# Three-deep shared-FFN pipeline after the expert blocks, with a reworked final summation and layer-norm tail

A Trainium2 kernel in raw Bass, reviewed for correctness before it was run.

## The reference

~~~python
import numpy as np
import jax
import jax.numpy as jnp
def _softmax(x, axis=-1):
    return jax.nn.softmax(x, axis=axis)
def _gelu(x):
    return jax.nn.gelu(x, approximate=True)
def _silu(x):
    return jax.nn.silu(x)
def _sigmoid(x):
    return jax.nn.sigmoid(x)
def _layernorm(x, axis=-1, eps=1e-05):
    m = jnp.mean(x, axis=axis, keepdims=True)
    v = jnp.var(x, axis=axis, keepdims=True)
    return (x - m) / jnp.sqrt(v + eps)
def _scatter_add(tgt, idx, src, axis=0):
    return tgt.at[idx].add(src)
def _segment_sum(src, seg, n):
    return jax.ops.segment_sum(src, seg, n)
kernel_name = 'mk_seq_postln_d1_jaxref_r8_d91f28'
def setup_inputs(seed: int=0):
    np.random.seed(seed)
    _w = jnp.asarray
    def _L0_attn_setup():
        import jax, jax.numpy as jnp
        import numpy as np
        HIDDEN = 256
        HEADS = 16
        HEAD_DIM = HIDDEN // HEADS
        NEG = -10000000000.0
        key = jax.random.key(seed)
        k1, k2, k3 = jax.random.split(key, 3)
        x = jax.random.normal(k1, (2, 256, HIDDEN), dtype=jnp.float32)
        w_qkv = jax.random.normal(k2, (HIDDEN, 3 * HIDDEN), dtype=jnp.float32) / np.sqrt(HIDDEN)
        w_out = jax.random.normal(k3, (HIDDEN, HIDDEN), dtype=jnp.float32) / np.sqrt(HIDDEN)
        return {'x': x, 'w_qkv': w_qkv, 'w_out': w_out}
    _L0_attn_in = _L0_attn_setup()
    def _L0_ffn_setup():
        import jax, jax.numpy as jnp
        import numpy as np
        E = 16
        D = 256
        H = 176
        HS = 2 * 176
        TOP_K = 6
        ROUTE_SCALE = 1.0
        key = jax.random.key(seed)
        ks = jax.random.split(key, 16)
        s = 0.02
        return {'x': jax.random.normal(ks[0], (4, 128, D), dtype=jnp.float32), 'gate_w': jax.random.normal(ks[1], (E, D), dtype=jnp.float32) * s, 'gate_b': jax.random.normal(ks[2], (E,), dtype=jnp.float32) * s, 'w1': jax.random.normal(ks[3], (E, H, D), dtype=jnp.float32) * s, 'b1': jax.random.normal(ks[4], (E, H), dtype=jnp.float32) * s, 'w2': jax.random.normal(ks[5], (E, D, H), dtype=jnp.float32) * s, 'b2': jax.random.normal(ks[6], (E, D), dtype=jnp.float32) * s, 'w3': jax.random.normal(ks[7], (E, H, D), dtype=jnp.float32) * s, 'b3': jax.random.normal(ks[8], (E, H), dtype=jnp.float32) * s, 'ws1': jax.random.normal(ks[9], (HS, D), dtype=jnp.float32) * s, 'bs1': jax.random.normal(ks[10], (HS,), dtype=jnp.float32) * s, 'ws2': jax.random.normal(ks[11], (D, HS), dtype=jnp.float32) * s, 'bs2': jax.random.normal(ks[12], (D,), dtype=jnp.float32) * s, 'ws3': jax.random.normal(ks[13], (HS, D), dtype=jnp.float32) * s, 'bs3': jax.random.normal(ks[14], (HS,), dtype=jnp.float32) * s}
    _L0_ffn_in = _L0_ffn_setup()
    _d = {'L0_attn_x': _L0_attn_in['x'], 'L0_attn_w_qkv': _L0_attn_in['w_qkv'], 'L0_attn_w_out': _L0_attn_in['w_out'], 'L0_ffn_gate_w': _L0_ffn_in['gate_w'], 'L0_ffn_gate_b': _L0_ffn_in['gate_b'], 'L0_ffn_w1': _L0_ffn_in['w1'], 'L0_ffn_b1': _L0_ffn_in['b1'], 'L0_ffn_w2': _L0_ffn_in['w2'], 'L0_ffn_b2': _L0_ffn_in['b2'], 'L0_ffn_w3': _L0_ffn_in['w3'], 'L0_ffn_b3': _L0_ffn_in['b3'], 'L0_ffn_ws1': _L0_ffn_in['ws1'], 'L0_ffn_bs1': _L0_ffn_in['bs1'], 'L0_ffn_ws2': _L0_ffn_in['ws2'], 'L0_ffn_bs2': _L0_ffn_in['bs2'], 'L0_ffn_ws3': _L0_ffn_in['ws3'], 'L0_ffn_bs3': _L0_ffn_in['bs3']}
    _x0 = _d['L0_attn_x']
    _d['L0_attn_x'] = jax.random.normal(jax.random.fold_in(jax.random.key(seed), 1), (8, 512, 256), dtype=_x0.dtype)
    del _x0
    return _d
def reference(L0_attn_x, L0_attn_w_qkv, L0_attn_w_out, L0_ffn_gate_w, L0_ffn_gate_b, L0_ffn_w1, L0_ffn_b1, L0_ffn_w2, L0_ffn_b2, L0_ffn_w3, L0_ffn_b3, L0_ffn_ws1, L0_ffn_bs1, L0_ffn_ws2, L0_ffn_bs2, L0_ffn_ws3, L0_ffn_bs3):
    def _L0_attn_ref(x, w_qkv, w_out):
        import jax, jax.numpy as jnp
        import numpy as np
        HIDDEN = 256
        HEADS = 16
        HEAD_DIM = HIDDEN // HEADS
        NEG = -10000000000.0
        b, s, _ = x.shape
        qkv = x @ w_qkv
        qkv = qkv.reshape(b, s, 3, HEADS, HEAD_DIM)
        q, k, v = (qkv[:, :, 0], qkv[:, :, 1], qkv[:, :, 2])
        scale = jnp.sqrt(jnp.float32(HEAD_DIM)).astype(x.dtype)
        q = q / scale
        scores = jnp.einsum('bqhd,bkhd->bhqk', q, k)
        causal_mask = jnp.arange(s)[:, None] >= jnp.arange(s)[None, :]
        scores = jnp.where(causal_mask[None, None], scores, NEG)
        attn = jax.nn.softmax(scores, axis=-1)
        out = jnp.einsum('bhqk,bkhd->bqhd', attn, v).reshape(b, s, HIDDEN)
        return out @ w_out
    def _L0_ffn_ref(x, gate_w, gate_b, w1, b1, w2, b2, w3, b3, ws1, bs1, ws2, bs2, ws3, bs3):
        import jax, jax.numpy as jnp
        import numpy as np
        E = 16
        D = 256
        H = 176
        HS = 2 * 176
        TOP_K = 6
        ROUTE_SCALE = 1.0
        shape = x.shape
        xf = x.reshape(-1, shape[-1])
        scores = xf @ gate_w.T
        probs = jax.nn.softmax(scores.astype(jnp.float32), axis=-1)
        biased = probs + gate_b
        _, idx = jax.lax.top_k(biased, TOP_K)
        weights = jnp.take_along_axis(probs, idx, axis=1) * ROUTE_SCALE
        weights = weights.astype(x.dtype)
        onehot = jax.nn.one_hot(idx, E, dtype=weights.dtype)
        cw = jnp.einsum('tk,tke->te', weights, onehot)
        def expert_step(y, params):
            W1, B1, W2, B2, W3, B3, c = params
            h = jax.nn.silu(xf @ W1.T + B1) * (xf @ W3.T + B3)
            out = h @ W2.T + B2
            return (y + c[:, None] * out, None)
        y0 = jnp.zeros_like(xf)
        y, _ = jax.lax.scan(expert_step, y0, (w1, b1, w2, b2, w3, b3, cw.T))
        z = jax.nn.silu(xf @ ws1.T + bs1) * (xf @ ws3.T + bs3) @ ws2.T + bs2
        return (y + z).reshape(shape)
    x = L0_attn_x
    x = _layernorm(x + _L0_attn_ref(x, L0_attn_w_qkv, L0_attn_w_out), axis=-1)
    x = _layernorm(x + _L0_ffn_ref(x, L0_ffn_gate_w, L0_ffn_gate_b, L0_ffn_w1, L0_ffn_b1, L0_ffn_w2, L0_ffn_b2, L0_ffn_w3, L0_ffn_b3, L0_ffn_ws1, L0_ffn_bs1, L0_ffn_ws2, L0_ffn_bs2, L0_ffn_ws3, L0_ffn_bs3), axis=-1)
    return x
_drawn_inputs = setup_inputs
def setup_inputs(seed=0):
    import zlib
    import numpy as np
    out = dict(_drawn_inputs(seed))
    spreads = {}
    factors = {'L0_ffn_gate_w': 8.0,
     'L0_ffn_gate_b': 8.0,
     'L0_ffn_w1': 8.0,
     'L0_ffn_b1': 8.0,
     'L0_ffn_w2': 8.0,
     'L0_ffn_b2': 26.424,
     'L0_ffn_w3': 8.0,
     'L0_ffn_b3': 8.0,
     'L0_ffn_ws1': 2.863,
     'L0_ffn_bs1': 23.304,
     'L0_ffn_ws2': 2.816,
     'L0_ffn_bs2': 14.499,
     'L0_ffn_ws3': 2.832,
     'L0_ffn_bs3': 25.831}
    for name, (base, spread) in spreads.items():
        noise = np.random.default_rng([zlib.crc32(name.encode()), seed]).standard_normal(out[name].shape)
        drawn = base * np.exp(spread * noise) if base else spread * noise
        out[name] = jnp.asarray(drawn.astype(out[name].dtype))
    for name, factor in factors.items():
        out[name] = (out[name] * factor).astype(out[name].dtype)
    return out
~~~

## The kernel before

This version passed the check below.

Parts that the change does not touch are left out, as marked.

~~~python
from contextlib import ExitStack
import numpy as np
import concourse.bass as bass
from concourse import mybir
P = 128
B, S, D = 8, 512, 256
HEADS, HD = 16, 16
E, H, HS, TOP_K = 16, 176, 352, 6
KD = D // P
QT = S // P
GH = 4
NG = HEADS // GH
SUBS = 8
STACK = 6 * HD
SHIFT_ROWS = 3
Q_BLOCKS = (0, 0, 0, 1, 1, 2)
K_BLOCKS = (0, 1, 2, 0, 1, 0)
FILLS = 11
T_ALL = B * S
PAY = 276
ID_COL = D + E
CAP = T_ALL + P
UNUSED_ROW = E * CAP
PAD_RUNS = 16
BLOCKS = 207
UNROLL = 12
SUMS = 3
LAST_BLOCKS = BLOCKS % UNROLL
HR = H - P
PACK = 64
HB = 2 * P
UP, W2_AT = 2 * H, 4 * H
W_COLS = W2_AT + 2 * D
W_E = 2 * W_COLS
BIAS_ROWS = 96
ST = 3
HALF = 2
HT_TOK = HALF * P
HALVES = T_ALL // HT_TOK
HC1 = 10
DEEP = 3
PART_ROOM = 13
T1 = ST * HC1
T_SH = ST * HALVES
EPS = 1e-5
MASKED = -1e30
TAKEN = -3.0e38
TWO_ONES = float(np.array([0x3F803F80], np.uint32).view(np.float32)[0])
ABOVE_ALL = 3.3e38
PROB_FILLS = [(kt, (2 * pair + i,)) for kt in (0, 1) for pair in range(2) for i in range(2)] + [
    (kt, (2 * pair, 2 * pair + 1)) for kt in (2, 3) for pair in range(2)]
PROB_FILLS_OF_SUB = [(0, 1), (2, 3), (4, 5), (6, 7), (8,), (9,), (10,), (11,)]
SF = len(PROB_FILLS)
ST_BANKS, SM_BANKS = 2, 3
assert SF % ST_BANKS == 0
SCORE_FILLS = (
    [(3, (h,)) for h in range(4)] + [(2, (h,)) for h in range(4)] + [(1, (0, 1)), (1, (2, 3)), (0, (0, 1, 2, 3))]
)
FILLS_OF_SUB = [
# ... lines 60 to 64 left out
MISC = {
# ... lines 66 to 70 left out
REST_AT = {(0, 2): 0, (0, 3): 1, (0, 6): 2, (0, 7): 3}
PARTS_AT = {(0, 3): 0, (0, 4): 1, (0, 7): 2, (1, 0): 3}
SUM_AT = {(1, 4): 0, (1, 6): 1}
STATS_AT = {(1, 5): 0, (1, 6): 1}
INVERSE_AT = (1, 7)
NORMALIZE_AT = {(2, 1): 0, (2, 2): 1}
ROUTE_AT = {(3, 1): 0, (3, 2): 1, (3, 4): 2, (3, 5): 3, (3, 6): 4}
SOFTMAX_AT = (3, 2)
SHIFT_AT = {(0, 3): 0, (0, 5): 1, (1, 3): 0, (1, 4): 1, (2, 2): 0, (2, 3): 1, (3, 1): 0, (3, 3): 1}
SPLIT_X_AT, LOW_X_AT = (3, 1), (3, 3)
ATTEND_AT = {1: 1, 2: 2, 3: 3}
READ_AT, ROWS_AT, RECIP_AT, NORM_AT, ATTEND_FIRST_AT = 3, 5, 5, 6, 7
PE_ORDER = [
# ... lines 84 to 88 left out
MAXIMA_AHEAD = [
# ... lines 90 to 94 left out
PROBS_AHEAD = [
# ... lines 96 to 100 left out
NEXT_BATCH = ("q0", "k0", "q1", "k1", "v0", "v1")
QK = NEXT_BATCH[:4]
BATCH_BEFORE = ("t0", "t1", "p0", "p1", "x0", "x1", "r", "d")
K_BY_ACT = 1
PROLOGUE = ["q0", "k0", "q1", "k1", "v0", "v1", "m"]
EPILOGUE = list(BATCH_BEFORE)
WARM_UP, KEEP_WARM = 16, 8
WARM_FOR_STAGE, WARM_FOR_SCORES = 4, 1
SCATTERS_AT = {(0, 1): 1, (0, 4): 1, (0, 6): 1}
# ... lines 110 to 112 left out
SCATTERS_LAST = {(0, s): 1 for s in (1, 2, 3, 4, 5, 6)}
# ... lines 114 to 116 left out
RANK_AT = (0, 0)
SPLIT_BIAS_AT = {(1 + n // 4, 2 * (n % 4)): n for n in range(8)}
ROWS_TILE = 1
FIRST_W_AT = {(0, 4): 0, (1, 0): 1, (1, 4): 2, (2, 0): 3, (2, 6): 4, (3, 2): 5}
EPILOGUE_AT = {2: ("t0", "t1"), 4: ("p0", "p1"), 7: ("x0", "x1"), 9: ("r",), 11: ("d",)}
NORMALIZE_TILE, SOFTMAX_TILE, STORE_X1_TILE, RANK_TILE = 6, 10, 9, 11
SCATTERS_UP_TO_INVERSE = 9
TABLE_TILES = (12, 13, 15)
PADS_FROM = 14
SCATTERS_FROM = 12
W_ITEMS = ST + E
W_ORDER = (0, 1, 14, 2, 3, 4, 5, 6, 7, 8, 9, 10, 11, 12, 13, 15)
W_ITEM_AT = {2: 6, 3: 7, 6: 8, 9: 9, 12: 10, 14: 11, 17: 12, 18: 13, 20: 14}
W_LOAD_AT = {13: 12, 15: 13, 17: 14}
W_FRONT, W_ON_SP = max(W_ITEM_AT.values()) + 1, min(W_LOAD_AT.values())
LATE_W = W_ITEMS - W_FRONT
LATE_TURNS, END_TURNS, PE_TURNS = 4, 1, 2
LATE_FROM = (0, 19, 28, 37)
LATE_W_AT = {LATE_FROM[m] + 4 + half: (m, half) for m in range(LATE_W) for half in range(2)}
LATE_LOAD_AT = {LATE_FROM[m] + half: (m, half) for m in range(LATE_W) for half in range(2)}
LATE_CHECK = 4
ON_PE = UNROLL * PE_TURNS
BIAS_LOADS = 16
BIAS_LOAD_AT = {n + 3: n for n in range(BIAS_LOADS)}
END_LOADS = BLOCKS - LAST_BLOCKS - END_TURNS * UNROLL
END_LOAD_AT = {END_LOADS + n: n for n in range(ST + 1)}
END_SPLIT_AT = {END_LOADS + 7 + 2 * i: i for i in range(ST)}
assert END_LOADS >= 4 * (T_ALL // P)
assert (W_ORDER[W_FRONT - ST] - (E - TOP_K)) * T_ALL >= P * (ON_PE + LATE_CHECK)
assert all((e - (E - TOP_K)) * T_ALL >= P * (UNROLL * LATE_TURNS + LATE_CHECK) for e in W_ORDER[W_FRONT - ST + 1:])
AFTER_SCORES, AFTER_ATTEND, AFTER_ROUTER, AFTER_RANK, AFTER_TABLES, AFTER_SCATTER = 2, 5, 9, 12, 13, 15
FINAL_ORDER = (0, 1, 2, 3, 10, 4, 5, 11, 6, 7, 12, 8, 9, 13, 14, 15)
FINAL_FIRST = 2
FINAL_GROUPS = ((0, 4), (4, 8), (8, 12), (12, 14), (14, 16))
NORMALIZED_BEHIND = 6
FINAL_FROM, DVE_LOW_UP_TO = T1 + 6, T1 + 9
SPLIT_FIRST_X1_AT = (3, 4)
CLEARED, CONSTS = 11, 14
Y_PIECES = B - 1
Y_ROWS = P * -(-(T_ALL + P) // (P * Y_PIECES))
GAP, GAP2 = 352, 3672
def fills_of(g, s):
    done = sum(FILLS_OF_SUB[g][:s])
# ... lines 160 to 167 left out
MISC_FIRST = [k for k in MISC if has(0, k[0], MISC[k])]
def fill_of(n, b=1):
    return n % 2, (b - 1) * (len(MISC) // 2) + (n + 1) // 2
def fill_no(b, key):
    if isinstance(b, int) and b == 0:
        return fill_of(len(PROLOGUE) + MISC_FIRST.index(key) + 1)
    keys = list(MISC)
    if isinstance(b, int) and b == B - 1:
        keys = [k for k in keys if has(b, k[0], MISC[k])]
    return fill_of(len(PROLOGUE) + len(MISC_FIRST) + keys.index(key) + 1, b)
FILLS_BEFORE_EPILOGUE = (
# ... lines 179 to 183 left out
def postln_layer(nc, xT, x, wqk, wv, wo, gw, gb, ws, we, be, b13, b2s, out):
    fp32, f32r, bf16 = mybir.dt.float32, mybir.dt.float32r, mybir.dt.bfloat16
    i32, u32 = mybir.dt.int32, mybir.dt.uint32
    ALU, ACT, AX = mybir.AluOpType, mybir.ActivationFunctionType, mybir.AxisListType
# ... lines 188 to 190 left out
    def sem(name):
        return ctx.enter_context(nc.semaphore(name))
    def sb(name, shape, dt=fp32, where=ctx):
        return where.enter_context(nc.sbuf_tensor(name, shape, dt))
    def sa(name, shape, dt=fp32):
        return sb(name, shape, dt, phase_a)
    with ctx:
        x1_d = nc.dram_tensor("x1_d", (T_ALL + P, D), fp32).ap()
        z_d = nc.dram_tensor("z_d", (T_ALL + P, D), fp32).ap()
        y_d = nc.dram_tensor("y_d", (T_ALL + P, D), fp32).ap()
        x1T_d = nc.dram_tensor("x1T_d", (B, P, KD, S), fp32).ap()
        xs_d = nc.dram_tensor("xs_d", (E * CAP + P, PAY), fp32).ap()
        pads_d = nc.dram_tensor("pads_d", (P, PAY), fp32).ap()
# ... lines 204 to 226 left out
        XT = [sa(f"xT_{n}", [P, KD, S], f32r) for n in ("hi", "lo")]
        WQK = [sa(f"wqk_{n}", [P, KD, 4, P], f32r) for n in ("hi", "lo")]
        WV = [sa(f"wv_{n}", [P, KD, D], f32r) for n in ("hi", "lo")]
# ... lines 230 to 242 left out
        WO = [sa(f"wo_{n}", [P, KD, D], f32r) for n in ("hi", "lo")]
        GW = sa("gw_hi_lo", [P, KD, 2 * E], f32r)
# ... lines 245 to 300 left out
        W = [w_shared[:, :, n] for n in range(2)]
# ... lines 302 to 308 left out
        sb("front_room", [P, PART_ROOM * W_E + W_COLS], where=phase_d)
        hidden.append(sb("hidden2", [P, HT_TOK], where=phase_d))
        h_hi.append(sb("h_hi2", [P, HT_TOK], f32r, phase_d))
        h_lo.append(sb("h_lo2", [P, HT_TOK], f32r, phase_d))
        phase_d.close()
        w_all = sb("we_hi_lo", [P, E, 2, W_COLS], f32r, phase_b)
# ... lines 315 to 318 left out
        W_END = [w_end[:, :, n] for n in range(2)]
        X1T_END = [X1T[0], sb("x1T_end", [P, 2, KD, HT_TOK], f32r)]
        x1T_late = [sb(f"x1T_late{n}", [P, KD, HT_TOK]) for n in range(HALVES - HC1 - 1)]
        fin_x = [sb(f"fin_x{n}", [P, HALF, D]) for n in range(HALVES)]
        fin_z = [sb(f"fin_z{n}", [P, HALF, D]) for n in range(HALVES)]
        fin_y = [sb(f"fin_y{n}", [P, HALF, D]) for n in range(HALVES)]
        fin_stats = sb("fin_stats", [P, HALVES, HALF, 6])
        fin_mv = sb("fin_mv", [P, HALVES, HALF, 2])
        fin_var = sb("fin_var", [P, HALVES, HALF])
        fin_rstd = sb("fin_rstd", [P, HALVES, HALF])
        fin_shift = sb("fin_shift", [P, HALVES, HALF])
        psum = ctx.enter_context(nc.psum_tensor("psum", [P, 8, S], fp32))
        st = [psum[:, n, :] for n in range(ST_BANKS)]
        sm = [psum[:, n, :] for n in (2, 4, 5)]
        ov = psum[:, 6, :]
        shared = [psum[:, n, :] for n in (3, 7)]
        shared_late = [psum[:, n, :] for n in (6, 7)]
        PROLOGUE_BANKS = [psum[:, n, :] for n in (2, 0, 1, 3, 6, 7)]
        uv_ps = [psum[:, n, :] for n in range(DEEP)]
        y_ps = [psum[:, 4 + n, :] for n in range(2)]
        late_ps = [psum[:, n, :] for n in (5, 4, 2, 3, 6, 7)]
# ... lines 340 to 451 left out
        LAST = B - 1
        STEPS_R = 11
        STORED = 32
        SCATTERS = QT * TOP_K
        TABLE_STEPS = 11
        RANKED = 3
# ... lines 458 to 472 left out
        def split_x1_of(T):
            return T // ST + 1 if T % ST == 1 and T // ST + 1 < HALVES else None
        def tokens_of(rows, t):
            return rows[t * S:t * S + S].rearrange("(q p) d -> p q d", p=P)
        def settle(eng, passed):
# ... lines 478 to 480 left out
        def by_blocks(eng, body):
# ... lines 482 to 485 left out
            for turn in range(BLOCKS // UNROLL - END_TURNS, BLOCKS // UNROLL):
                body(UNROLL * turn, False, False)
            body(BLOCKS - LAST_BLOCKS, False, True)
        def adds_by_turns(eng, body):
            a_turn = 16 * (UNROLL // SUMS)
            for turn in range(LATE_TURNS):
                body(UNROLL * turn, a_turn * turn, turn == 0, False)
            with eng.Fori(0, BLOCKS // UNROLL - LATE_TURNS - END_TURNS) as turn:
                body(UNROLL * turn + LATE_TURNS * UNROLL, a_turn * turn + a_turn * LATE_TURNS, False, False)
            for turn in range(BLOCKS // UNROLL - END_TURNS, BLOCKS // UNROLL):
                body(UNROLL * turn, a_turn * turn, False, False)
            body(BLOCKS - LAST_BLOCKS, a_turn * (BLOCKS // UNROLL), False, True)
        def blocks_of(last):
            return LAST_BLOCKS if last else UNROLL
        def deep_of(T):
            return T % DEEP if T < T1 else bank_of(T)
        def bank_of(T):
            return (T + (T >= T1)) % 2
        def sum_of(hc):
            return y_ps[hc % 2] if hc < HC1 else late_ps[hc - HC1]
        def unit_rows(i, q):
            return fin_x[i][:, q, :] if i < HC1 else sum_of(i)[:, q * D:q * D + D]
        def units_before(m, late):
            return sum((i >= HC1) == late for i in FINAL_ORDER[:m])
        @block.sync
        def _(sp):
# ... lines 512 to 539 left out
            def set_third_sum(piece):
                rows = y_d[Y_ROWS * piece:min(Y_ROWS * piece + Y_ROWS, T_ALL + P)]
                sp.dma_start(rows.rearrange("(q p) d -> p q d", p=P),
                             pad_block[:, 0:D].unsqueeze(1).to_broadcast([P, rows.shape[0] // P, D])).then_inc(y_set, 16)
            def iteration(b, par):
                last = isinstance(b, int) and b == LAST
# ... lines 546 to 624 left out
            def load_blocks(j0, first, last):
# ... lines 626 to 635 left out
                for k in range(blocks_of(last)):
                    if not (first and k < 4):
                        sp.wait_ge(xt_full, j0 + (k - 3))
                        sp.wait_ge(xb_used, j0 + (k - 3))
                    sp.dma_start(xb[k % 4][:], xs_d[bass.ds(rows[k], P), :]).then_inc(xb_loaded[k % 4], 16)
            def load_final(i, src, dst):
                sp.dma_start(dst[i][:], rows_of(src, i)).then_inc((fin_third_loaded if src is y_d else fin_loaded)[i], 16)
            def store_final(k):
                i = FINAL_ORDER[k]
                sp.wait_ge(fin_done, k + 1)
                sp.dma_start(rows_of(out, i), fin_x[i][:]).then_inc(out_stored, 16)
            table = tables[:].rearrange("o q j -> o (q j)")
            sp.sem_inc(x1_stored, STORED)
# ... lines 649 to 682 left out
            for k in range(HALVES):
                store_final(k)
            sp.wait_ge(out_stored, 16 * HALVES)
        @block.tensor
        def _(pe):
# ... lines 688 to 698 left out
            def scores_for_max(G, par, g, f):
# ... lines 700 to 713 left out
                nc.tensor.matmul(diagonal, ident_bf[:], causal[:].unsqueeze(1).to_broadcast([P, n_heads, P]),
                                 start=False, stop=True, skip_group_check=True).then_inc(sm_full, 1)
            def scores(G, par, g, s):
                for f in PROB_FILLS_OF_SUB[s]:
# ... lines 718 to 818 left out
            def iteration(b, par):
                whole = isinstance(b, int)
                for g in range(NG):
                    G = 4 * b + g
# ... lines 823 to 860 left out
            for G in range(2):
                for f in range(FILLS):
                    scores_for_max(G, 0, G, f)
                    if (G, f) == (1, 1):
                        for bank in range(2):
                            pe.wait_ge(misc_free[bank], 3)
                        transpose_max(*fill(fill_of(len(PROLOGUE))), 0, 0)
            pe.wait_ge(ones_set, 2)
            pe.wait_ge(w_lo_done, 4)
            for b in range(B):
                iteration(b, b % 2)
            def epilogue(t):
                if t == 0:
                    for kt in (1, 2, 3):
                        attend(NG * B - 1, LAST % 2, NG - 1, kt)
                if t == ROWS_TILE:
                    transpose_out(NG * B - 1)
                for stage in EPILOGUE_AT.get(t, ()):
                    misc_stage(B, 0, stage, fill(epilogue_fill(stage), shared_late), LAST % 2)
            def shared_up(T):
                t, hc, n = T % ST, T // ST, deep_of(T)
                if T < ST:
                    pe.wait_ge(wt_lo, t + 1)
                if T1 <= T < T1 + ST:
                    pe.wait_ge(end_lo, t + 1)
                if t == 0:
                    pe.wait_ge(x1T_lo_done, hc + 1)
                if T in (T1, T1 + 1):
                    pe.wait_ge(hb_done, BLOCKS - 1 + T - T1)
                elif T >= T1:
                    pe.wait_ge(hidden_done, T - 1)
                elif T >= DEEP:
                    pe.wait_ge(hidden_done, T - DEEP + 1)
                src = x1T_at(hc)
                for i in range(2):
                    last = three_pass(uv_ps[n][:, i * HT_TOK:(i + 1) * HT_TOK],
                                      lambda a, k: weights_at(T)[a][:, t, 2 * i + k, :],
                                      lambda b, k: src[:, b, k, :])
                last.then_inc(uv_tile_full, 1)
            def shared_down(T):
                t, hc, n = T % ST, T // ST, deep_of(T)
                pe.wait_ge(h_lo_done, T + 1)
                if t == 0 and hc in (HC1, HC1 + 1):
                    pe.wait_ge(y_out, BLOCKS - 1 + hc - HC1)
                elif t == 0 and 2 <= hc < HC1:
                    pe.wait_ge(z_done, hc - 1)
                for j in range(HALF):
                    for m, (a, b) in enumerate(PARTS3):
                        last = nc.tensor.matmul(
                            sum_of(hc)[:, j * D:j * D + D], (h_hi, h_lo)[a][n][:, j * P:j * P + P],
                            weights_at(T)[b][:, t, 4:6, :].rearrange("p d n -> p (d n)"),
                            start=t == 0 and j == 0 and m == 0, stop=hc < HC1 and t == ST - 1 and m == 2, skip_group_check=True)
                last.then_inc(down_done, 1)
            def add_sums(m):
                i = FINAL_ORDER[m]
                pe.wait_ge(fin_third_loaded[i], 16)
                pe.wait_ge(fin_loaded[i], 32)
                for q in range(HALF):
                    for n, rows in enumerate((fin_x, fin_z, fin_y)):
                        last = nc.tensor.matmul(sum_of(i)[:, q * D:q * D + D], ident[:], rows[i][:, q, :], start=False,
                                                stop=n == 2, skip_group_check=True)
                last.then_inc(fin_banked, 1)
            def block_tables():
                pe.wait_ge(table_step, TABLE_STEPS)
                nc.tensor.transpose(tables_ps[0:4, 0:P], of_block[:], ident[:])
                for q in range(2):
                    last = nc.tensor.matmul(tables_ps[:, P + q * P:2 * P + q * P],
                                            expert_of[:, q:q + 1].to_broadcast([P, P]), ident[:], start=True, stop=True)
                last.then_inc(blocks_full, 1)
            def x_rows(j0, k):
# ... lines 931 to 934 left out
            def block_up(j0, k, e, at, first):
                uv = uv_ps[k % 2][:, 0:UP]
                if not (first and k < 2):
                    pe.wait_ge(hb_done, j0 + (k - 1))
# ... lines 939 to 942 left out
                else:
                    nc.tensor.matmul(uv, one_expert[:, bass.ds(e, 1)].to_broadcast([BIAS_ROWS, P]), bias_parts[:],
                                     start=True, stop=False)
                for d in range(KD):
                    for a, b in PARTS3:
# ... lines 948 to 1016 left out
            for T in range(T1):
                shared_up(T)
                if T >= DEEP:
                    shared_down(T - DEEP)
                epilogue(T)
                if T == TABLE_TILES[2]:
                    block_tables()
            for T in range(T1 - DEEP, T1):
                shared_down(T)
            expert_nos = tables[:, 2:4, :].rearrange("o q j -> o (q j)")
            pe.wait_ge(bias_step, 8)
# ... lines 1028 to 1034 left out
            earlier = [nc.snap(r, min_val=0, max_val=W_E * (E - 1)) for r in two_before]
            end, k = BLOCKS - LAST_BLOCKS, LAST_BLOCKS - 1
            shared_up(T1)
            block_hT(end, k, False)
            block_down(end, k - 1, earlier[0], False)
            shared_up(T1 + 1)
            block_down(end, k, earlier[1], False)
            for T in range(T1 + 2, T_SH):
                shared_up(T)
                shared_down(T - 2)
                m = T - FINAL_FROM
                if m >= 0 and FINAL_ORDER[m] >= HC1:
                    add_sums(m)
            shared_down(T_SH - 2)
            shared_down(T_SH - 1)
            for m in range(T_SH - FINAL_FROM, HALVES):
                if FINAL_ORDER[m] >= HC1:
                    add_sums(m)
        @block.scalar
        def _(act):
            def copy(dst, src, scale=1.0):
                return nc.scalar.activation(dst, src, ACT.Copy, scale=scale)
            def probabilities(G, fills):
                for f in fills:
                    kt, heads = PROB_FILLS[f]
                    n, width = len(heads), S - kt * P
                    act.wait_ge(st_full, SF * G + (f + 1))
                    if not (isinstance(G, int) and G == 0):
# ... lines 1063 to 1086 left out
            def misc_stage(b, g, stage, no, misc=None):
# ... lines 1088 to 1108 left out
                elif stage == "m":
                    G = 4 * b + (g + 1)
# ... lines 1111 to 1143 left out
            def iteration(b, par):
                whole = isinstance(b, int)
                for g in range(NG):
                    G = 4 * b + g
# ... lines 1148 to 1172 left out
            copy(GW[:, :, 0:E], gw_raw[:]).then_inc(w_hi_done, 1)
            for n, stage in enumerate(PROLOGUE[:-1]):
                misc_stage(-1, 0, stage, fill_of(n + 1), PROLOGUE_BANKS[n])
                if n == K_BY_ACT:
                    bank, count = fill_of(n + 1)
                    act.wait_ge(misc_free[bank], count)
                    for j in range(len(K_BLOCKS)):
                        if K_BLOCKS[j] == 0:
                            act.dma_start(stack_k[0][j:STACK:STACK // HD, 0:HEADS // 2, :],
                                          parts[1][0][:, 0, :]).then_inc(stack_loaded[0], 16)
            split_x(1)
            misc_stage(-1, 3, "m", fill_of(len(PROLOGUE)))
            act.wait_ge(w_lo_done, 4)
            for b in range(B):
                iteration(b, b % 2)
            def epilogue(t):
                if t == ROWS_TILE - 1:
                    read_attn(NG * B - 1)
                for stage in EPILOGUE_AT.get(t, ()):
                    no = epilogue_fill(stage)
                    misc_stage(B, 0, stage, no, shared_late[no[0]])
            def silu(T):
                n = deep_of(T)
                act.wait_ge(uv_tile_full, T + 1)
                if T >= T1:
                    act.wait_ge(h_lo_done, T - 1)
                elif T >= DEEP:
                    act.wait_ge(h_lo_done, T - DEEP + 1)
                nc.scalar.activation(hidden[n][:], uv_ps[n][:, 0:HT_TOK], ACT.Silu,
                                     bias=bias[:, 0, T % ST:T % ST + 1]).then_inc(gated_done, 1)
            def high(T):
                act.wait_ge(hidden_done, T + 1)
                if T >= T1:
                    act.wait_ge(down_done, T - 1)
                elif T >= DEEP:
                    act.wait_ge(down_done, T - DEEP + 1)
                copy(h_hi[deep_of(T)][:], hidden[deep_of(T)][:]).then_inc(h_hi_done, 1)
            def high_x(j0, k, early):
                act.wait_ge(xt_full, j0 + (k + 1))
                if not (early and k < 2):
                    act.wait_ge(uv_full, j0 + (k - 1))
                copy(xb_hi[k % 2][:], xt_ps[k % 2][:, 0:D].rearrange("p (d t) -> p d t", d=KD)).then_inc(x_hi_done, 1)
            def high_h(j0, k, early):
                act.wait_ge(ht_full, j0 + (k + 1))
# ... lines 1217 to 1219 left out
            def block_silu(j0, k, early):
                act.wait_ge(uv_full, j0 + (k + 1))
                if not (early and k < 2):
                    act.wait_ge(ht_full, j0 + (k - 1))
                nc.scalar.activation(hb[k % 2][:, 0:H], uv_ps[k % 2][:, 0:H], ACT.Silu).then_inc(silu_done, 1)
            def seed_biases(j0, k, e):
                act.wait_ge(hb_done, j0 + (k + 1))
                copy(uv_ps[k % 2][:, 0:UP], bias_tab[:, bass.ds(e * UP, UP)]).then_inc(seeded, 1)
            def split_end_w(i):
                act.wait_ge(end_loaded, 16 * ST)
# ... lines 1230 to 1242 left out
            def load_late_w(m, half):
                if m == 0:
                    act.wait_ge(down_done, T1)
                else:
                    act.wait_ge(late_w_lo, 2 * m)
                cols = late_cols(half)
                act.dma_start(late_raw[:, cols], we[W_ORDER[W_FRONT - ST + m], :, cols]).then_inc(late_w_loaded[half], 16)
            def load_biases(n):
                rows = be.rearrange("(n e) u -> n (e u)", n=BIAS_LOADS)
                size = E // BIAS_LOADS * UP
                act.dma_start(bias_tab[:, n * size:n * size + size],
                              rows[n:n + 1, :].to_broadcast([P, size])).then_inc(tab_loaded, 16)
            def load_end(n):
                if n < ST:
# ... lines 1257 to 1308 left out
            def normalized(m):
                i = FINAL_ORDER[m]
                act.wait_ge(fin_shift_done, [first <= m for first, _ in FINAL_GROUPS].count(True))
                for q in range(HALF):
                    last = nc.scalar.activation(fin_x[i][:, q, :], unit_rows(i, q), ACT.Identity,
# ... lines 1314 to 1382 left out
        def _(dve):
# ... lines 1384 to 1457 left out
            def rows_recip(G):
                dve.wait_ge(rows_full, G + 1)
                rows = ov.rearrange("p (q h c) -> p q h c", q=QT, h=GH)
                nc.vector.reciprocal(recip[:], rows[:, :, :, HD]).then_inc(recip_done, 1)
            def norm_rows(G, g):
                dve.wait_ge(recip_done, G + 1)
# ... lines 1464 to 1468 left out
            def route(t, tp, no, part):
                base = STEPS_R * t
                if part == 0:
                    dve.wait_ge(misc_full[no[0]], no[1])
                    rows = banks_of(t + 1)[no[0]][:, 0:2 * E * QT].rearrange("p (q e) -> p q e", q=QT)
                    nc.vector.tensor_copy(logit_lo[:], rows[:, :, E:2 * E]).then_inc(router_step, 1)
                    dve.wait_ge(router_step, base + 1)
                    nc.vector.tensor_tensor(logits[:], rows[:, :, 0:E], logit_lo[:], ALU.add).then_inc(
                        misc_free[no[0]], 1)
                elif part == 1:
# ... lines 1479 to 1568 left out
            def iteration(b, par):
                whole = isinstance(b, int)
                for g in range(NG):
                    G = 4 * b + g
# ... lines 1573 to 1639 left out
            def ones(n):
                rows = stack_k[n][STACK:STACK + SHIFT_ROWS, :, :].rearrange("p h t -> p (h t)").bitcast(fp32)
                nc.vector.memset(rows, TWO_ONES).then_inc(ones_set, 1)
            nc.vector.memset(biased[:, :, E:E + 2], ABOVE_ALL).then_inc(cleared, 1)
            nc.vector.memset(ones_bf[:], 1.0).then_inc(warm_set, 1)
# ... lines 1645 to 1666 left out
            for G in range(2):
                for f in range(FILLS):
                    maxima(G, G, f, G)
                    if (G, f) == (1, 2):
                        for part in range(3):
                            split_shift(0, 0, fill_of(len(PROLOGUE)), part)
            for b in range(B):
                iteration(b, b % 2)
            def hide(T):
                n = deep_of(T)
                dve.wait_ge(gated_done, T + 1)
                nc.vector.scalar_tensor_tensor(hidden[n][:], uv_ps[n][:, HT_TOK:2 * HT_TOK],
                                               bias[:, 1, T % ST:T % ST + 1], hidden[n][:], ALU.add,
                                               ALU.mult).then_inc(hidden_done, 1)
            def low(T):
                dve.wait_ge(h_hi_done, T + 1)
                n = deep_of(T)
                nc.vector.tensor_tensor(h_lo[n][:], hidden[n][:], h_hi[n][:].bitcast(fp32),
                                        ALU.subtract).then_inc(h_lo_done, 1)
            def shared_out(hc):
                dve.wait_ge(down_done, ST * (hc + 1))
                if hc >= 2:
                    dve.wait_ge(z_stored[hc % 2], 16 * (hc // 2))
# ... lines 1690 to 1707 left out
            def block_hide(j0, k):
                dve.wait_ge(silu_done, j0 + (k + 1))
                nc.vector.tensor_tensor(hb[k % 2][:, 0:H], uv_ps[k % 2][:, H:2 * H], hb[k % 2][:, 0:H], ALU.mult).then_inc(
                    hb_done, 1)
            def low_end_w(i):
# ... lines 1713 to 1733 left out
            def final_stats(m):
                i = FINAL_ORDER[m]
                if i < HC1:
                    early = units_before(m, False) + 1
                    dve.wait_ge(fin_sum, early)
                    dve.wait_ge(fin_third_loaded[i], 16)
                    nc.vector.tensor_tensor(fin_x[i][:], fin_x[i][:], fin_y[i][:], ALU.add).then_inc(fin_third, 1)
                    dve.wait_ge(fin_third, early)
                else:
                    dve.wait_ge(fin_banked, units_before(m, True) + 1)
                for q in range(HALF):
                    last = nc.vector.bn_stats(fin_stats[:, m, q, :], unit_rows(i, q))
                last.then_inc(fin_stats_done, 1)
                dve.wait_ge(fin_stats_done, m + 1)
                settle(dve, passed_dve)
                for q in range(HALF):
                    last = nc.vector.bn_aggr(fin_mv[:, m, q, :], fin_stats[:, m, q, :])
                last.then_inc(fin_mv_done, 1)
                for first, end in FINAL_GROUPS:
                    if m == end - 1:
                        units = slice(first, end)
                        dve.wait_ge(fin_mv_done, m + 1)
                        nc.vector.tensor_scalar(fin_var[:, units, :], fin_mv[:, units, :, 1], EPS, None,
                                                ALU.add).then_inc(fin_var_done, 1)
            def final_shift(k):
                units = slice(*FINAL_GROUPS[k])
                dve.wait_ge(fin_rstd_done, k + 1)
                nc.vector.scalar_tensor_tensor(fin_shift[:, units, :], fin_mv[:, units, :, 0], -1.0,
                                               fin_rstd[:, units, :], ALU.mult, ALU.mult).then_inc(fin_shift_done, 1)
            def low_t(stage):
                no, k = epilogue_fill(stage), int(stage[1])
                dve.wait_ge(misc_free[no[0]], no[1])
                nc.vector.tensor_tensor(t_lo[:, k, :], t_raw[:, k, :], t_hi[:, k, :].bitcast(fp32),
                                        ALU.subtract).then_inc(t_lo_done, 1)
            for T in range(T1):
                for stage in EPILOGUE_AT.get(T - 1, ()):
                    if stage[0] in "tx":
# ... lines 1771 to 1790 left out
            for k in range(2):
                low_x(0, k, True)
                weights_of(0, k)
            by_blocks(dve, blocks)
            end, k = BLOCKS - LAST_BLOCKS, LAST_BLOCKS - 1
            hide(T1)
            low_h(end, k)
            hide(T1 + 1)
            low(T1)
            low_x1(HC1 + 1)
            for T in range(T1 + 2, FINAL_FROM + HALVES):
                if T < T_SH:
                    hide(T)
                if T - 1 < DVE_LOW_UP_TO:
                    low(T - 1)
                if T < T_SH and split_x1_of(T) is not None:
                    low_x1(split_x1_of(T))
                m = T - FINAL_FROM
                for k, (_, end) in enumerate(FINAL_GROUPS):
                    if m == end + 1:
                        final_shift(k)
                if m >= 0:
                    final_stats(m)
            final_shift(len(FINAL_GROUPS) - 1)
        @block.gpsimd
        def _(pool):
            def mask(G, kt):
                pool.wait_ge(exp_done, SF * G + (4, 8, 10, 12)[kt])
                settle(pool, passed_pool)
                diag = probs[kt][:, :, 0:P]
                nc.gpsimd.affine_select(out=diag, in_=diag, pattern=[[0, GH], [1, P]], compare_op=ALU.is_ge,
                                        fill=0.0, base=0, channel_multiplier=-1).then_inc(mask_done, 1)
            def split_x(nb):
# ... lines 1824 to 1847 left out
            def iteration(b, par):
                whole = isinstance(b, int)
                for g in range(NG):
                    G = 4 * b + g
# ... lines 1852 to 1927 left out
            nc.gpsimd.iota(carry[:], pattern=[[CAP, E]], base=1, channel_multiplier=0,
                           allow_small_or_imprecise_dtypes=True).then_inc(consts, 1)
            nc.gpsimd.iota(step[:], pattern=[[CAP, E], [P, T_ALL // P]], base=1, channel_multiplier=0,
                           allow_small_or_imprecise_dtypes=True).then_inc(consts, 1)
            nc.gpsimd.iota(block_no[:], pattern=[[P, 2]], base=0, channel_multiplier=1,
                           allow_small_or_imprecise_dtypes=True).then_inc(consts, 1)
            nc.gpsimd.iota(expert_no[:], pattern=[[1, E]], base=0, channel_multiplier=0,
                           allow_small_or_imprecise_dtypes=True).then_inc(consts, 1)
            for tile in range(4):
                last_part(0, tile)
# ... lines 1938 to 1940 left out
            def low(T):
                pool.wait_ge(h_hi_done, T + 1)
                n = deep_of(T)
                nc.gpsimd.tensor_tensor(h_lo[n][:], hidden[n][:], h_hi[n][:].bitcast(fp32),
                                        ALU.subtract).then_inc(h_lo_done, 1)
            def bias_rows():
                pool.wait_ge(wt_lo, W_FRONT)
# ... lines 1948 to 1971 left out
            def final_sum(m):
                i = FINAL_ORDER[m]
                pool.wait_ge(fin_loaded[i], 32)
                nc.gpsimd.tensor_tensor(fin_x[i][:], fin_x[i][:], fin_z[i][:], ALU.add).then_inc(fin_sum, 1)
            for n in range(sum(SCATTERS_LAST.values()), SCATTERS):
                scatter(LAST - 2, LAST % 2, n)
# ... lines 1978 to 1988 left out
            def final_inverse(k):
                first, end = FINAL_GROUPS[k]
                units = slice(first, end)
                pool.wait_ge(fin_var_done, k + 1)
                nc.gpsimd.tensor_tensor(fin_rstd[:, units, :], fin_var[:, units, :],
                                        half_neg[:, 0:HALF * (end - first)].rearrange("p (m q) -> p m q", q=HALF),
                                        ALU.pow).then_inc(fin_rstd_done, 1)
            for T in range(FINAL_FROM, FINAL_FROM + HALVES):
                m = T - FINAL_FROM
                if DVE_LOW_UP_TO <= T < T_SH:
                    low(T)
                if m == 0:
                    final_sum(0)
                    final_sum(1)
                for k, (_, end) in enumerate(FINAL_GROUPS):
                    if m == end:
                        final_inverse(k)
                if m + 2 < HALVES and FINAL_ORDER[m + 2] < HC1:
                    final_sum(m + 2)
            final_inverse(len(FINAL_GROUPS) - 1)
def laid_out(i):
    f = {k: np.asarray(v) for k, v in i.items()}
    x = f["L0_attn_x"]
    wqkv = f["L0_attn_w_qkv"].reshape(KD, P, 3, 2, HEADS // 2, HD)
    wqk = wqkv[:, :, 0:2].transpose(1, 0, 3, 2, 5, 4).reshape(P, KD * 4 * P)
    wv = f["L0_attn_w_qkv"].reshape(KD, P, 3, D)[:, :, 2].transpose(1, 0, 2).reshape(P, KD * D)
    ws = np.zeros((ST, P, 6, P), np.float32)
    b13 = np.zeros((P, 2, ST), np.float32)
    padded = np.zeros((ST * P, D), np.float32)
    for n, (w, bias) in enumerate((("L0_ffn_ws1", "L0_ffn_bs1"), ("L0_ffn_ws3", "L0_ffn_bs3"))):
        padded[0:HS] = f[w]
        ws[:, :, 2 * n:2 * n + 2, :] = padded.reshape(ST, P, KD, P).transpose(0, 3, 2, 1)
# ... lines 2021 to 2025 left out
    we = np.zeros((E, P, W_COLS), np.float32)
    for n, name in enumerate(("L0_ffn_w1", "L0_ffn_w3")):
        w = f[name].transpose(0, 2, 1).reshape(E, KD, P, H)
        for k in range(KD):
# ... lines 2030 to 2049 left out
def kernel(**inputs):
# ... lines 2051 to 2054 left out
    for name, a in laid_out(inputs).items():
        a = np.ascontiguousarray(a)
        arrays[f"in_{name}"] = a
        args[name] = nc.dram_tensor(f"in_{name}", a.shape, mybir.dt.from_np(a.dtype), kind="ExternalInput").ap()
    args["out"] = nc.dram_tensor("out_0", (T_ALL, D), mybir.dt.float32, kind="ExternalOutput").ap()
# ... lines 2060 to 2063 left out
~~~

## The change

After the expert blocks, the remaining shared-FFN tiles now rotate through three sets of `hidden`/`h_hi`/`h_lo` instead of two, the third being the new `*_end` buffers, while their up-projections stay on two PSUM banks. The tensor engine can then run each down-projection three tiles behind its up-projection. For the last three units GpSimd adds `fin_z` into `fin_x` beforehand, so the tensor engine folds in two row sets instead of three and does so between the last down-projections. The last normalisation group is split in two so that less work waits on the final unit.

~~~diff
--- before.py
+++ after.py
@@ -146,9 +146,10 @@
 assert all((e - (E - TOP_K)) * T_ALL >= P * (UNROLL * LATE_TURNS + LATE_CHECK) for e in W_ORDER[W_FRONT - ST + 1:])
 AFTER_SCORES, AFTER_ATTEND, AFTER_ROUTER, AFTER_RANK, AFTER_TABLES, AFTER_SCATTER = 2, 5, 9, 12, 13, 15
 FINAL_ORDER = (0, 1, 2, 3, 10, 4, 5, 11, 6, 7, 12, 8, 9, 13, 14, 15)
 FINAL_FIRST = 2
-FINAL_GROUPS = ((0, 4), (4, 8), (8, 12), (12, 14), (14, 16))
+FINAL_GROUPS = ((0, 4), (4, 8), (8, 12), (12, 14), (14, 15), (15, 16))
+SUMMED_FROM = HALVES - DEEP
 NORMALIZED_BEHIND = 6
 FINAL_FROM, DVE_LOW_UP_TO = T1 + 6, T1 + 9
 SPLIT_FIRST_X1_AT = (3, 4)
 CLEARED, CONSTS = 11, 14
@@ -326,8 +327,11 @@
         fin_mv = sb("fin_mv", [P, HALVES, HALF, 2])
         fin_var = sb("fin_var", [P, HALVES, HALF])
         fin_rstd = sb("fin_rstd", [P, HALVES, HALF])
         fin_shift = sb("fin_shift", [P, HALVES, HALF])
+        hidden.append(sb("hidden_end", [P, HT_TOK]))
+        h_hi.append(sb("h_hi_end", [P, HT_TOK], f32r))
+        h_lo.append(sb("h_lo_end", [P, HT_TOK], f32r))
         psum = ctx.enter_context(nc.psum_tensor("psum", [P, 8, S], fp32))
         st = [psum[:, n, :] for n in range(ST_BANKS)]
         sm = [psum[:, n, :] for n in (2, 4, 5)]
         ov = psum[:, 6, :]
@@ -497,9 +501,11 @@
             body(BLOCKS - LAST_BLOCKS, a_turn * (BLOCKS // UNROLL), False, True)
         def blocks_of(last):
             return LAST_BLOCKS if last else UNROLL
         def deep_of(T):
-            return T % DEEP if T < T1 else bank_of(T)
+            return T % DEEP if T < T1 else (0, 1, DEEP)[T % DEEP]
+        def uv_of(T):
+            return deep_of(T) if T < T1 else bank_of(T)
         def bank_of(T):
             return (T + (T >= T1)) % 2
         def sum_of(hc):
             return y_ps[hc % 2] if hc < HC1 else late_ps[hc - HC1]
@@ -877,9 +883,9 @@
                     transpose_out(NG * B - 1)
                 for stage in EPILOGUE_AT.get(t, ()):
                     misc_stage(B, 0, stage, fill(epilogue_fill(stage), shared_late), LAST % 2)
             def shared_up(T):
-                t, hc, n = T % ST, T // ST, deep_of(T)
+                t, hc, n = T % ST, T // ST, uv_of(T)
                 if T < ST:
                     pe.wait_ge(wt_lo, t + 1)
                 if T1 <= T < T1 + ST:
                     pe.wait_ge(end_lo, t + 1)
@@ -908,18 +914,22 @@
                     for m, (a, b) in enumerate(PARTS3):
                         last = nc.tensor.matmul(
                             sum_of(hc)[:, j * D:j * D + D], (h_hi, h_lo)[a][n][:, j * P:j * P + P],
                             weights_at(T)[b][:, t, 4:6, :].rearrange("p d n -> p (d n)"),
-                            start=t == 0 and j == 0 and m == 0, stop=hc < HC1 and t == ST - 1 and m == 2, skip_group_check=True)
+                            start=t == 0 and j == 0 and m == 0,
+                            stop=(hc < HC1 or hc == HALVES - 1) and t == ST - 1 and m == 2, skip_group_check=True)
                 last.then_inc(down_done, 1)
             def add_sums(m):
                 i = FINAL_ORDER[m]
                 pe.wait_ge(fin_third_loaded[i], 16)
-                pe.wait_ge(fin_loaded[i], 32)
+                if m < SUMMED_FROM:
+                    pe.wait_ge(fin_loaded[i], 32)
+                else:
+                    pe.wait_ge(fin_sum, HC1 + m - SUMMED_FROM + 1)
                 for q in range(HALF):
-                    for n, rows in enumerate((fin_x, fin_z, fin_y)):
+                    for rows in (fin_x, fin_z, fin_y) if m < SUMMED_FROM else (fin_x, fin_y):
                         last = nc.tensor.matmul(sum_of(i)[:, q * D:q * D + D], ident[:], rows[i][:, q, :], start=False,
-                                                stop=n == 2, skip_group_check=True)
+                                                stop=rows is fin_y and m < HALVES - 1, skip_group_check=True)
                 last.then_inc(fin_banked, 1)
             def block_tables():
                 pe.wait_ge(table_step, TABLE_STEPS)
                 nc.tensor.transpose(tables_ps[0:4, 0:P], of_block[:], ident[:])
@@ -1040,17 +1050,16 @@
             shared_up(T1 + 1)
             block_down(end, k, earlier[1], False)
             for T in range(T1 + 2, T_SH):
                 shared_up(T)
-                shared_down(T - 2)
+                if T >= T1 + DEEP:
+                    shared_down(T - DEEP)
                 m = T - FINAL_FROM
                 if m >= 0 and FINAL_ORDER[m] >= HC1:
                     add_sums(m)
-            shared_down(T_SH - 2)
-            shared_down(T_SH - 1)
-            for m in range(T_SH - FINAL_FROM, HALVES):
-                if FINAL_ORDER[m] >= HC1:
-                    add_sums(m)
+            for n in range(DEEP):
+                add_sums(SUMMED_FROM + n)
+                shared_down(T_SH - DEEP + n)
         @block.scalar
         def _(act):
             def copy(dst, src, scale=1.0):
                 return nc.scalar.activation(dst, src, ACT.Copy, scale=scale)
@@ -1193,19 +1202,15 @@
                     misc_stage(B, 0, stage, no, shared_late[no[0]])
             def silu(T):
                 n = deep_of(T)
                 act.wait_ge(uv_tile_full, T + 1)
-                if T >= T1:
-                    act.wait_ge(h_lo_done, T - 1)
-                elif T >= DEEP:
+                if T >= DEEP:
                     act.wait_ge(h_lo_done, T - DEEP + 1)
-                nc.scalar.activation(hidden[n][:], uv_ps[n][:, 0:HT_TOK], ACT.Silu,
+                nc.scalar.activation(hidden[n][:], uv_ps[uv_of(T)][:, 0:HT_TOK], ACT.Silu,
                                      bias=bias[:, 0, T % ST:T % ST + 1]).then_inc(gated_done, 1)
             def high(T):
                 act.wait_ge(hidden_done, T + 1)
-                if T >= T1:
-                    act.wait_ge(down_done, T - 1)
-                elif T >= DEEP:
+                if T >= DEEP:
                     act.wait_ge(down_done, T - DEEP + 1)
                 copy(h_hi[deep_of(T)][:], hidden[deep_of(T)][:]).then_inc(h_hi_done, 1)
             def high_x(j0, k, early):
                 act.wait_ge(xt_full, j0 + (k + 1))
@@ -1674,9 +1679,9 @@
                 iteration(b, b % 2)
             def hide(T):
                 n = deep_of(T)
                 dve.wait_ge(gated_done, T + 1)
-                nc.vector.scalar_tensor_tensor(hidden[n][:], uv_ps[n][:, HT_TOK:2 * HT_TOK],
+                nc.vector.scalar_tensor_tensor(hidden[n][:], uv_ps[uv_of(T)][:, HT_TOK:2 * HT_TOK],
                                                bias[:, 1, T % ST:T % ST + 1], hidden[n][:], ALU.add,
                                                ALU.mult).then_inc(hidden_done, 1)
             def low(T):
                 dve.wait_ge(h_hi_done, T + 1)
@@ -1740,8 +1745,10 @@
                     nc.vector.tensor_tensor(fin_x[i][:], fin_x[i][:], fin_y[i][:], ALU.add).then_inc(fin_third, 1)
                     dve.wait_ge(fin_third, early)
                 else:
                     dve.wait_ge(fin_banked, units_before(m, True) + 1)
+                    if i == HALVES - 1:
+                        dve.wait_ge(down_done, T_SH)
                 for q in range(HALF):
                     last = nc.vector.bn_stats(fin_stats[:, m, q, :], unit_rows(i, q))
                 last.then_inc(fin_stats_done, 1)
                 dve.wait_ge(fin_stats_done, m + 1)
@@ -1810,9 +1817,10 @@
                     if m == end + 1:
                         final_shift(k)
                 if m >= 0:
                     final_stats(m)
-            final_shift(len(FINAL_GROUPS) - 1)
+            for k in (-2, -1):
+                final_shift(len(FINAL_GROUPS) + k)
         @block.gpsimd
         def _(pool):
             def mask(G, kt):
                 pool.wait_ge(exp_done, SF * G + (4, 8, 10, 12)[kt])
@@ -1994,17 +2002,19 @@
                                         half_neg[:, 0:HALF * (end - first)].rearrange("p (m q) -> p m q", q=HALF),
                                         ALU.pow).then_inc(fin_rstd_done, 1)
             for T in range(FINAL_FROM, FINAL_FROM + HALVES):
                 m = T - FINAL_FROM
+                if T == DVE_LOW_UP_TO:
+                    pool.wait_ge(h_lo_done, T)
                 if DVE_LOW_UP_TO <= T < T_SH:
                     low(T)
                 if m == 0:
                     final_sum(0)
                     final_sum(1)
                 for k, (_, end) in enumerate(FINAL_GROUPS):
                     if m == end:
                         final_inverse(k)
-                if m + 2 < HALVES and FINAL_ORDER[m + 2] < HC1:
+                if m + 2 < HALVES and (FINAL_ORDER[m + 2] < HC1 or m + 2 >= SUMMED_FROM):
                     final_sum(m + 2)
             final_inverse(len(FINAL_GROUPS) - 1)
 def laid_out(i):
     f = {k: np.asarray(v) for k, v in i.items()}
~~~

## The check

The check is the build for the chip, then a run in the instruction-level simulator with its race detector on. The run must end, and the outputs must be finite and agree with the reference within bounds. The ways it can end:

A. it passes
B. a data race: two accesses to the same memory (SBUF, PSUM or DRAM) that nothing orders, a PSUM bank conflict among them
C. a semaphore race: a wait that different increments can meet, or an increment or clear that is not ordered with a wait and can change what the wait sees
D. deadlock or hang: instructions wait on each other for ever, whether the build finds the cycle, the simulator stops, or the run times out
E. NaN or inf turns up in an output or on the way
F. wrong values: finite, but they differ from the reference by more than the check allows
G. a read of memory that was never written or still holds another tile's data, or an access out of bounds
H. the build refuses the kernel: no space, an operand or instruction that the hardware rules do not allow, or a check of the builder such as low-precision accumulation
I. the chip stops the program with an error

## The review, before the run

Constants: T1 = 30, T_SH = 48, FINAL_FROM = 36, DVE_LOW_UP_TO = 39, SUMMED_FROM = 13.

**Hidden buffers.** For T ≥ 30, `(0, 1, DEEP)[T % DEEP]` gives 0, 1, 3, 0, 1, 3.
- Slot 2 lived in `phase_d` and is correctly skipped. The appended `*_end` tensors are index 3.
- Tiles 30 and 31 follow 27 and 28 in slots 0 and 1, so a distance of three holds across the boundary.
- `silu(T)` waits `h_lo_done >= T-2`, so low(T-3), and before it hide and high, have finished with `hidden`.
- `high(T)` waits `down_done >= T-2`, so down(T-3) has read `h_hi` and `h_lo`. low(T) inherits this through `h_hi_done`.

**PSUM up banks.** `uv_of` still alternates banks 0 and 1. From T = 32 on, `shared_up(T)` waits `hidden_done >= T-1`, which is hide(T-2), the last reader of that bank. The visible accesses to `uv_ps` in silu, hide and shared_up all use `uv_of`, so index 3 never reaches the three-entry list.

**Space and aliasing.** The visible tail, `w_end` to `fin_shift`, is about 129 KiB and the new buffers add 3 KiB. `w_all`, whose space this tail appears to reuse, is 152 KiB, so it should fit. The new bytes would fall on a late expert's weights. Their first writer is silu(32), behind up(32), which the PE issues after the last `block_down`. The order holds.

**`h_lo_done` from two engines.** DVE does low up to 38 and GpSimd from 39. The old, tighter silu wait ordered them. The looser one would not, but `pool.wait_ge(h_lo_done, T)` at T = 39 demands all 39 earlier increments. DVE reaches low(38) needing only `fin_sum` values that GpSimd has already posted, so there is no cycle.

**PE order.** Downs 30..44 run in the loop at T = 33..47. The tail is add 13, down 45, add 14, down 46, add 15, down 47.
- Unit 13 (tiles 39–41) and unit 14 (42–44) are fully accumulated before their adds.
- Unit 15's bank is started by down(45) over both halves, so add 15 accumulates. down(47) completes it and carries `stop`.
- DVE waits `fin_banked` and also `down_done >= T_SH` before reading unit 15, so there is no bank conflict.

**`fin_sum`.** Ten early units give 1..10, then m = 13, 14, 15 give 11, 12, 13. This matches `HC1 + m - SUMMED_FROM + 1`. All increments come from GpSimd in order.
- final_sum(13) follows low(47), which needs high(47), which needs down(44). The PE issues down(44) before add 13.
- final_sum(14) follows inverse(2), which needs DVE final_stats(11) and none of the tail adds.
- Each final_sum waits `fin_loaded[i] >= 32`. The PE still waits on `fin_third_loaded`.

**Groups.** Six groups end at 4, 8, 12, 14, 15, 16.
- GpSimd inverses run at m = 4, 8, 12, 14, 15 and after the loop.
- DVE shifts run at m = 5, 9, 13, 15, then 4 and 5 are issued after the loop.
- `normalized(14)` needs five shifts and `normalized(15)` six. All are posted.
- One-unit slices give matching [P, 1, 2] operands.

**`fin_banked`.** Adds run at m = 4, 7, 10, 13, 14, 15, and `units_before(m, True)+1` gives 1..6.

**Numerics.** One fp32 add moves from the identity matmul to GpSimd. The difference is negligible.

**Least trust.** The slot parity at the block boundary. Tile 30 used to take slot 1 and now takes slot 0, and the last block (k = 2) also has parity 0. If the omitted `high_h`/`low_h` wrote `h_hi`/`h_lo` themselves, high(30) could overwrite slot 0 before `block_down(end, k)`. The visible block code uses its own `hb`, `xb` and `xb_hi` with its own semaphores, so separate transposed-hidden buffers are likely. The unseen ACT ordering is the other residue, but in the waits that the diff rewrites in `silu` and `high`, every wait there became looser.

Chances: A 82%, B 6%, C 3%, D 4%, E 0.5%, F 1.5%, G 1%, H 1.5%, I 0.5%.

Forecast: A

## The result

The version passed the check. It also gave the right result on a Trainium2 chip.

## An earlier try

An earlier version of this change failed with a semaphore race:

~~~text
SemaphoreRace: PE (I-12665) waits for semaphore $178 h_lo_done >= 39, which can be met by DVE (I-19520) (incremented it to 39) and also by Pool (I-21435) (incremented it to 40): on hardware the wait may pass after either.
~~~

From that version to this one:

~~~diff
--- before.py
+++ after.py
@@ -1812,19 +1812,20 @@
                     low(T - 1)
                 if T < T_SH and split_x1_of(T) is not None:
                     low_x1(split_x1_of(T))
                 m = T - FINAL_FROM
                 for k, (_, end) in enumerate(FINAL_GROUPS):
                     if m == end + 1:
                         final_shift(k)
                 if m >= 0:
                     final_stats(m)
-            final_shift(len(FINAL_GROUPS) - 1)
+            for k in (-2, -1):
+                final_shift(len(FINAL_GROUPS) + k)
         @block.gpsimd
         def _(pool):
             def mask(G, kt):
                 pool.wait_ge(exp_done, SF * G + (4, 8, 10, 12)[kt])
                 settle(pool, passed_pool)
                 diag = probs[kt][:, :, 0:P]
                 nc.gpsimd.affine_select(out=diag, in_=diag, pattern=[[0, GH], [1, P]], compare_op=ALU.is_ge,
                                         fill=0.0, base=0, channel_multiplier=-1).then_inc(mask_done, 1)
             def split_x(nb):
@@ -1996,18 +1997,20 @@
             def final_inverse(k):
                 first, end = FINAL_GROUPS[k]
                 units = slice(first, end)
                 pool.wait_ge(fin_var_done, k + 1)
                 nc.gpsimd.tensor_tensor(fin_rstd[:, units, :], fin_var[:, units, :],
                                         half_neg[:, 0:HALF * (end - first)].rearrange("p (m q) -> p m q", q=HALF),
                                         ALU.pow).then_inc(fin_rstd_done, 1)
             for T in range(FINAL_FROM, FINAL_FROM + HALVES):
                 m = T - FINAL_FROM
+                if T == DVE_LOW_UP_TO:
+                    pool.wait_ge(h_lo_done, T)
                 if DVE_LOW_UP_TO <= T < T_SH:
                     low(T)
                 if m == 0:
                     final_sum(0)
                     final_sum(1)
                 for k, (_, end) in enumerate(FINAL_GROUPS):
                     if m == end:
                         final_inverse(k)
                 if m + 2 < HALVES and (FINAL_ORDER[m + 2] < HC1 or m + 2 >= SUMMED_FROM):
~~~

## Which parts matter

Each of these was run through the same check:

- the change without its part at lines 917 to 1044 (from `pe.wait_ge(fin_loaded[i], 32)`) of the kernel before: failed with a data race ("RaceCondition: Single-core race (core 0) / WRITE(fin_x13) without proper synchronization with prior op READ(fin_x13) which is PE instruction #7027, but this WRITE is only synchronized with PE instructions through #7020. / Prior Instruction I-12818 :  PE Matmult wait:S[fin_loaded13]>=32 out=[dt.float32@psum_set+1536:[[4096, 128], [1, 256]]] in=[dt.float32@fin_x13_set:[[512, 128], [1, 256]], dt.float32@ident_set:[[128, 128], [1, 128]]] start_tensor_calc=False stop_tensor_calc=False tile_size=(128, 128) tile_position=(0, 0) ")
- the change without its part at lines 1048 to 1207 (from `shared_down(T_SH - 2)`) of the kernel before: was refused by the build ("IndexError: list index out of range /   line 2076, in kernel: postln_layer(nc, **args) /   line 1064, in postln_layer: @block.scalar")

## Why

**Two engines on `h_lo_done`.** This is the place an earlier try broke. DVE runs `low(T - 1)` while `T - 1 < DVE_LOW_UP_TO`, so it covers tiles up to 38; GpSimd takes 39 onward. The PE's `pe.wait_ge(h_lo_done, T + 1)` for tile 38 asks for 39. That value must mean DVE has finished tile 38, not that GpSimd has finished 39 while 38 is pending.

The earlier version was rejected on exactly that wait: the tool named DVE for the increment to 39 and Pool for 40. The change had loosened ACT's `silu` wait from `T - 1` to `T - DEEP + 1`. For tile 40 that is from 39 to 38, which no longer proves tile 38. That the old bound did the ordering, with `silu(40)` standing before `high(39)` on ACT, fits the passing version, but ACT's order is left out.

Now `pool.wait_ge(h_lo_done, T)` at T = 39 holds GpSimd until all 39 earlier increments are in. It cannot close a cycle. DVE reaches `low(38)` after `final_stats(0)` to `final_stats(2)`, which need `fin_sum` up to 3. GpSimd issues those three sums at m = 0, before the new wait.

**`fin_x` of units 13 to 15.** GpSimd now writes them in `final_sum` and the PE reads them in `add_sums`. The order comes from `pe.wait_ge(fin_sum, HC1 + m - SUMMED_FROM + 1)`, that is 11, 12 and 13 after ten early sums. With lines 917 to 1044 reverted, the PE waits for the loads alone (`fin_third_loaded` and `fin_loaded`) and reads `fin_x` while GpSimd may write it. That run failed with a race on `fin_x13`. The revert also restored `shared_down(T - 2)`, which would repeat down(45); the report does not reach that.

**Slot 3 against `uv_ps`.** `deep_of` now yields 3, while `uv_ps` has `DEEP` = 3 entries, so readers of the up bank must use `uv_of`. The run without lines 1048 to 1207 restored `uv_ps[n]` in `silu` and stopped in the scalar block with `IndexError: list index out of range`. Banks 0 and 1 are also the right ones: `late_ps` puts unit 12's sum in bank 2. That collision was not run.

**Three-deep reuse.** `silu` and `high` wait for low and down of tile T − 3. Tiles 30, 31 and 32 take slots 0, 1 and 3, so the distance of three holds across T1.

**Unit 15's bank.** The tail runs add 13, down(45), add 14, down(46), add 15, down(47). Down(45) carries `start`, so add 15 accumulates. Placed before down(45), the added rows would be overwritten: in "PSUM — Partial Sum Buffer" of the Trainium skill a first matmul clears the written-bits of the whole bank over the quadrants it writes. DVE adds `dve.wait_ge(down_done, T_SH)`, since `fin_banked` comes before down(47). Neither slip was run.

**Group counts.** There are six groups. DVE's `m == end + 1` fires at m = 5, 9, 13 and 15 only, so two shifts remain after the loop, and `for k in (-2, -1)` issues both. The earlier version issued only the last. By count it reaches five, while `normalized(15)` waits for six, and unit 14's `fin_shift` stays unwritten. The semaphore race was reported first, so that fault was not run by itself.

**Not settled.** The runs do not isolate the slot choice at the block boundary, the `stop` flags or the extra `down_done` wait. The placement of the `*_end` buffers rests on the pass, since parts of the layout are left out. No timing is shown.

## On a chip

The version also gave the right result on a Trainium2 chip, as the result states. One good run does not cover every relative timing of PE, DVE, ACT and GpSimd; "PSUM — Partial Sum Buffer" of the Trainium skill says that two engines in one bank and quadrant at once raise an error and can corrupt data. Against that stand the waits in the code and the race detector's pass.

## The review in hindsight

The forecast was right. The deciding step was the section on `h_lo_done`: it saw that the looser `silu` wait no longer orders DVE's lows before GpSimd's, and that `pool.wait_ge(h_lo_done, T)` restores the order without a cycle. The earlier try, which lacked this line, failed with the race that the line prevents. The count of shifts (5, 9, 13, 15, then two after the loop) closed the other place that the repair touched.

The `fin_sum` values and the remark that index 3 never reaches the three-entry list match the two runs with a part left out.

One argument is narrow: "every wait there became looser" was offered as comfort about ACT. A looser wait lowers the risk of a deadlock but raises that of a race; the review weighed that race apart, in its section on `h_lo_done`. The place given least trust, slot parity at the block boundary, was met by no failing run.

## What to carry to other kernels

When a pipeline is made deeper and its waits are loosened, look for other orderings those waits supplied, above all where two engines increment one semaphore; if one engine's increments are meant to come first and a wait asks for less than the total, check that something orders the second engine's first increment after the first engine's last, for example a wait for the first engine's full count. When one index function is split in two, check every list it indexes against the new range. When an add moves to another engine, check that the reader waits on the new writer, and that it keeps its waits on any loads it still reads directly.
